# A change to a kernel

A Trainium2 kernel in raw Bass. Each change is traced through the code before it is run; then its result is given, and at the end why.

## The inputs

The reference program's inputs, by name, type and shape:

~~~text
x: float32 [8, 256, 1024]
ctx_4096: float32 [8, 256, 1024]
L0_attn_q_weight: float32 [1024, 1024]
L0_attn_q_scale: float32 [1024]
L0_attn_k_weight: float32 [256, 1024]
L0_attn_k_scale: float32 [256]
L0_attn_v_weight: float32 [256, 1024]
L0_attn_v_scale: float32 [256]
L0_attn_o_weight: float32 [1024, 1024]
L0_attn_o_scale: float32 [1024]
L0_xattn_Wq_d: float32 [1024, 128]
L0_xattn_W_qk: float32 [128, 1024]
L0_xattn_Wkv_d: float32 [1024, 64]
L0_xattn_Wv_u: float32 [64, 1024]
L0_ffn_U1: float32 [1024, 256]
L0_ffn_V1: float32 [256, 5504]
L0_ffn_U2: float32 [2752, 256]
L0_ffn_V2: float32 [256, 1024]
L0_ffn_b1: float32 [5504]
L0_ffn_b2: float32 [1024]
~~~

## The kernel

This version passes the check below. Parts that the changes do not touch are left out, as marked.

~~~python
from contextlib import ExitStack
import concourse.bass as bass
from concourse import mybir
F32 = mybir.dt.float32
F32R = mybir.dt.float32r
F16 = mybir.dt.float16
ALU = mybir.AluOpType
ACT = mybir.ActivationFunctionType
AX = mybir.AxisListType
BATCH, SEQ, D = 8, 256, 1024
P = 128
TOK = BATCH * SEQ
KB = D // P
GT = 512
NG = TOK // GT
TILES = GT // P
GB = GT // SEQ
QT = SEQ // P
HEADS, KV_HEADS = 32, 8
HD = D // HEADS
REP = HEADS // KV_HEADS
KVD = KV_HEADS * HD
KT = KVD // P
UH = GB * REP
HP = REP // 2
SUB = 3 * HD
XH, XD = 16, 64
XPAIRS = XH // 2
LQ = 128
XUH = GB * 2
INTER, RANK = 2752, 256
RB = RANK // P
FB = (INTER + P - 1) // P
FLAST = INTER - (FB - 1) * P
CB = 4
CHUNKS = (FB + CB - 1) // CB
LN_EPS = 1e-5
SIGN_EPS = 1e-8
PASSES = ((0, 0), (0, 1), (1, 0))
AHEAD = 3
LEAD = 2 * UH
Q_STACKS = 4
GROUP_HEADS = KV_HEADS * UH
SELF_UNITS = NG * KV_HEADS
SELF_HEADS = SELF_UNITS * UH
ON_SCALAR = (1, 3, 5, 7)
PT_RING, FOLD_RING = 8, 4
QB, VB, OB = KB, KB + KT, KB + 2 * KT
NSC = OB + KB
def attention_order(first, heads, side, lead):
    order = []
# ... lines 52 to 98 left out
    order = [("ones",), ("scales",), row(0), ("wload", QB), row(1), row(2), row(3), ("scales_out",)]
# ... lines 100 to 113 left out
        def put(i, *piece, side=side):
            side.setdefault(i, []).extend(piece)
# ... lines 116 to 223 left out
def z_turn(g, i):
    return [("turn", "z", g, i // 2, i % 2), ("split", "z", g, i // 2, i % 2)]
# ... lines 226 to 231 left out
    order = [("xg_load", 0, j) for j in range(XPAIRS)]
# ... lines 233 to 261 left out
                side.setdefault(10 + 2 * i, []).append(z_turn(0, i))
            for i, at in enumerate((5, 15)):
                side.setdefault(at, []).append([("u1_load", i)])
                side.setdefault(at + 6, []).append([("u1_split", i)])
                side.setdefault(at + 10, []).append([("u1_rest", i)])
        body, late = attention_order(g * XPAIRS * XUH, XPAIRS * XUH, side, lead)
        order += body
    return order + late
def ffn_order():
    order = [("u2_zero",), ("iw_load", 0), ("b1_load",), ("iw_load", 1)]
    down = lambda g, i: [("down", g, i // 2, i % 2)] + ([("down_out", g, i // 2)] if i % 2 else [])
    for i in range(2 * RB):
        order += down(0, i)
        if i == 1:
            order += [("b2_load",), ("iw", 0, 0)]
    order += [("iw", 0, 1), ("b1",), ("b1_out",)]
    for g in range(NG):
        plan = {f: [] for f in range(FB)}
        if g:
            for i in range(2 * TILES):
                plan[i + 1].append([("y", g - 1, i), ("y_out", g - 1, i)])
                if i in (1, 3):
                    plan[i + 2].append([("y_load", g - 1, i // 2 + 2)])
        if g + 1 < NG:
            for i, f in enumerate((5, 6, 7, 11)):
                plan[f].append([("load", "z", g + 1, i)])
                plan[f + 1].append([("norm", "z", g + 1, i)])
            for i in range(2 * TILES):
                plan[i + 9].append(z_turn(g + 1, i))
            for i in range(2 * RB):
                plan[i + 17].append(down(g + 1, i))
        if g == 0:
            for c in range(2, CHUNKS):
                plan[CB * (c - 2)].insert(0, [("iw_load", c)])
            for i in range(RB):
                plan[3 + CB * i].append([("v2_load", i)])
        plan[FB - 2].append([("y_load", g, 0)])
        plan[FB - 1].append([("y_load", g, 1)])
        if g == NG - 1:
            plan[FB - 1] += [[("y_load", g, 2)], [("y_load", g, 3)]]
        for f in range(FB):
            order.append(("dw", g, f))
            if f + 2 < FB:
                order.append(("iw", g, f + 2))
            elif g + 1 < NG:
                order.append(("iw", g + 1, f + 2 - FB))
            order.append(("gu", g, f))
            order += [piece[0] for piece in plan[f]]
            if f:
                order.append(("z", g, f - 1))
            for piece in plan[f]:
                order += piece[1:]
        order += [("z", g, FB - 1), ("z_out", g)]
    for i in range(2 * TILES):
        order += [("y", NG - 1, i), ("y_out", NG - 1, i)]
    return order
ORDER = self_order() + [("phase", 2)] + cross_order() + [("phase", 3)] + ffn_order()
BANKED = {"scales": "scales_out", "sturn": "sevac", "turn": "split", "row_v": "row_v_out", "row_o": "row_o_out",
          "k": "k_out", "v": "v_out", "q": "q_out", "top": "top_out", "o": "o_out", "lowq": "lowq_out",
          "lowkv": "lowkv_out", "xq": "xq_out", "vup": "vup_out", "xfin": "xfin_out", "b1": "b1_out",
          "down": "down_out", "y": "y_out"}
CHUNKED = ("q", "o", "down", "lowkv")
# ... lines 324 to 332 left out
        elif step[0] in back:
# ... lines 334 to 338 left out
def ordinals(*kinds):
    return {step: i for i, step in enumerate(s for s in ORDER if s[0] in kinds)}
def row_buffers():
    out, before, last, count = {}, {}, {}, {"xin": 0, "xres": 0}
# ... lines 343 to 348 left out
        elif step[0] in ("o_load", "v2_load") or step in (("u1_load", 0), ("raw_load", 1)):
# ... lines 350 to 358 left out
        before[step] = last.get((ring, b))
        last[ring, b] = step
    return out, before
BANK_USE, LENT = bank_uses()
ROWS, ROWS_BEFORE = row_buffers()
SPLIT = ordinals("split")
NORM = ordinals("norm")
BN_OF = {}
# ... lines 367 to 369 left out
ON_VECTOR = [("y", 0, m) for m in range(TILES)]
POOL_NORM = {s: i for i, s in enumerate(s for s in NORM if s[1:] not in ON_VECTOR)}
SIGN = ordinals("sign")
EVAC_SIGN = ordinals("sevac")
STACK = ordinals("k_out", "q_out")
XSTACK = ordinals("xq_out")
STORES = {}
# ... lines 377 to 382 left out
    def __init__(self, eng):
        self.eng, self.met = eng, {}
    def wait_ge(self, sem, value):
        if self.met.get(id(sem), 0) < value:
            self.eng.wait_ge(sem, value)
            self.met[id(sem)] = value
def as_f32(a):
    return a.bitcast(F32) if a.dtype == F32R else a
def build_program(nc, x, ctx_in, wq, qs, wk, ks, wv, vs, wo, os_, wq_d, w_qk, wkv_d, wv_u,
                  u1, v1, u2, v2, b1, b2, out):
    ctx = ExitStack()
    def sb(name, shape, dt, where=ctx):
        return where.enter_context(nc.sbuf_tensor(name, shape, dt))
    def semaphore(name):
        return ctx.enter_context(nc.semaphore(name))
    x1 = nc.dram_tensor("x1_scratch", [TOK, D], F32, kind="Internal").ap()
    x2 = nc.dram_tensor("x2_scratch", [TOK, D], F32, kind="Internal").ap()
# ... lines 400 to 428 left out
    OT = [sb("attnT_hi", [P, KB, GT], F16, mem), sb("attnT_lo", [P, KB, GT], F16, mem)]
# ... lines 430 to 441 left out
    PT = wide[0:PT_RING]
    prob, probT = wide[0:3], wide[3:9]
    mem = ExitStack()
    hi_lo = lambda name, shape: [sb(f"{name}_{n}", shape, F32R, mem) for n in ("hi", "lo")]
# ... lines 446 to 463 left out
    u2_all = sb("u2_all", [P, FB, RANK], F32, mem)
    zT = [sb(f"zT_{n}", [P, RB, GT], F32R, mem) for n in ("hi", "lo")]
    hT3 = [sb(f"hT3_{n}", [P, KB, GT], F32R, mem) for n in ("hi", "lo")]
    u1s = [sb(f"u1_{n}", [P, KB, RANK], F32R, mem) for n in ("hi", "lo")]
    v2s = [sb(f"v2_{n}", [P, RB, D], F32R, mem) for n in ("hi", "lo")]
    v1_all = sb("v1_all", [P, RB, 2, INTER], F32, mem)
    v1s = [[sb(f"v1_{n}{i}", [P, 2, RB, P], F32R, mem) for n in ("hi", "lo")] for i in range(3)]
    u2s = [[sb(f"u2_{n}{i}", [P, RB, P], F32R, mem) for n in ("hi", "lo")] for i in range(3)]
    pT = [[sb(f"pT{i}_{n}", [P, RB, GT], F32R, mem) for n in ("hi", "lo")] for i in range(2)]
    inner = [sb(f"inner{i}", [P, GT], F32, mem) for i in range(2)]
    inner_hl = [sb(f"inner_hl{i}", [P, 2, GT], F32R, mem) for i in range(2)]
    b1c = sb("b1_cols", [P, 2 * FB], F32, mem)
    b2_all = sb("b2_all", [P, D], F32, mem)
    mem.close()
    b1_rows = inner[1]
    bank = [ctx.enter_context(nc.psum_tensor(f"bank{i}", [P, GT], F32)) for i in range(8)]
    tops, tiles, mixed, summed = bank[0:2], bank[2:4], bank[4], bank[5]
    scores, turned, attn, proj = bank[0:3], bank[3:5], bank[5], bank[6:8] + bank[4:6]
    z_banks = bank[4:6]
    names = ("consts scale_landed scale_mixed scale_cols abs chan mean_dve sign sign_set diag row_set "
             "row_copied ln_stat ln_pow ln_done y_applied split_hi split_lo stack_hi stack_lo v_set "
             "v_norm ones_set pre_scored pre_maxed top_hi top_lo tiled tile_exped folded mixed mix_copied summed sum_turned "
             "recip recip_set attn_out attn_hi attn_lo o_dve scored maxed exped flipped valued "
             "raw_vu raw_hi raw_lo cq_hi cq_lo ckv_hi ckv_lo xstack_hi xstack_lo "
             "xv_dve xv_act xrecip xcopied xnormed xadded "
             "u2_zero b1_zero b1_landed b1_set b2_landed u1_hi u1_lo p_hi p_lo v2_hi v2_lo "
             "iw_zero iw_hi iw_lo dw_hi dw_lo gate_up silu inner inner_hi inner_lo z_done z_hi z_lo y_dve").split()
    sem = {n: semaphore(n) for n in names}
    proj_full = [semaphore(f"proj{i}_full") for i in range(4)]
    evacuated = [semaphore(f"turned{i}_evacuated") for i in range(2)]
    landed = {"xin": [semaphore(f"xin{i}_landed") for i in range(3)],
              "xres": [semaphore(f"x_res{i}_landed") for i in range(2)]}
    stored = [semaphore(f"x_res{i}_stored") for i in range(2)]
    top_stacked = [semaphore(f"top_rows{i}_stacked") for i in range(2)]
    stacked = [semaphore(f"hi_lo{i}_stacked") for i in range(2)]
    xstacked = [semaphore(f"xhi_lo{i}_stacked") for i in range(2)]
    xg_landed = [semaphore(f"x_group{j}_landed") for j in range(XPAIRS)]
    x2_stored = [semaphore(f"x2_stored{j}") for j in range(XPAIRS)]
    iw_landed = [semaphore(f"inner_weights{c}_landed") for c in range(CHUNKS)]
    last_stored = [semaphore(f"last_out_stored{m}") for m in range(TILES)]
    def bank_of(*out_step):
        b, use, _ = BANK_USE[out_step]
        return proj[b], proj_full[b], use
# ... lines 507 to 513 left out
        if kind in ("row_v_out", "row_o_out"):
            return sem["row_copied"], 1 if kind == "row_v_out" else at[0] + 2
        if kind in ("k_out", "q_out"):
# ... lines 517 to 534 left out
            return sem["b1_set"], 1
        if kind == "down_out":
            return sem["p_lo"], RB * at[0] + at[1] + 1
        return sem["y_dve"], 2 * (at[0] * 2 * TILES + at[1]) + 2
    def bank_free(e, *out_step):
        giver = BANK_USE[out_step][2]
        if giver:
            e.wait_ge(*copied_out(*giver))
    def row_of(*load_step):
        ring, b, use = ROWS[load_step]
        return row_tile[ring][b], landed[ring][b], 16 * (use + 1)
# ... lines 546 to 552 left out
            return sem["u1_lo"], load[1] + 1
# ... lines 554 to 556 left out
            return sem["v2_lo"], load[1] + 1
        return stored[ROWS[load][1]], 16 * STORES[load]
    def normed(step):
        if step[1:] in ON_VECTOR:
            return sem["y_applied"], step[3] + 1
        return sem["ln_done"], POOL_NORM[step] + 1
    def self_rows_used(e):
        _, full, use = bank_of("q_out", NG - 1, KV_HEADS - 1)
        e.wait_ge(full, use + 1)
    def query_stacks_used(e):
        uses = NG * (KT + KB) // 2
        for b in range(2):
            e.wait_ge(stacked[b], 48 * uses)
        e.wait_ge(sem["tiled"], SELF_HEADS - UH)
    def x1_ready(e, g):
        for m in range(TILES):
            e.wait_ge(*released(("o_load", g, m)))
    def turned_into(ph):
        return hT if ph == "x" else hT3 if ph == "z" else actT[ph]
    def group_turned(e, ph, g):
        e.wait_ge(sem["split_lo"], max(SPLIT["split", ph, g, m, 1] for m in range(TILES)) + 1)
    def rows_low(e):
        for kind in ("lowq_out", "lowkv_out"):
            _, full, use = bank_of(kind, NG - 1)
            e.wait_ge(full, use + 1)
    def turned_free(e, ph, g):
        if ph == "z" and g == 0:
            rows_low(e)
        if ph == "c" and g == 0:
            self_rows_used(e)
        if ph == "y" and g == 0:
            query_stacks_used(e)
        if g:
            last_use = {"x": ("q_out", g - 1, KV_HEADS - 1), "y": ("lowq_out", g - 1), "c": ("lowkv_out", g - 1),
                        "z": ("down_out", g - 1, RB - 1)}[ph]
            _, full, use = bank_of(*last_use)
            e.wait_ge(full, use + 1)
    def x_sums_of(n):
        b, r = divmod(n % XUH, 2)
        return [row_sums[n // XUH % 3][:, b * QT + a, r:r + 1] for a in range(QT)]
    def head_of(n):
        U, i = divmod(n, UH)
        return (*divmod(U, KV_HEADS), *divmod(i, REP))
    def weight_rows(idx):
        if idx < VB:
            tile = rows(wq, idx) if idx < QB else rows(wk, idx - QB)
            return tile.rearrange("(i d) n -> d i n", d=HD)
        if idx < OB:
            return rows(wv, idx - VB)
        return rows(wo, idx - OB)
    def sign_home(idx):
        return sWo[:, :, (idx - OB) * P:(idx - OB + 1) * P] if idx >= OB else sW[:, :, idx * P:(idx + 1) * P]
    def inner_gu(f, n):
        return v1_all[:, :, :, f * P:f * P + n].rearrange("p r s n -> p s r n")
    RAW_SPLIT = {1: 2, 0: 3, 2: 4, 3: 5}
    ROW_FIRST = {"v": (VB, KT), "o": (OB, KB)}
    row_numbers = {("v", 0): 0, ("o", 0): 1, ("o", 1): 2}
    diag_first = {("v", 0): 0, ("o", 0): KT, ("o", 1): KT + 4}
    def tensor_program(e):
        pe = e.eng
        for kind, *at in ORDER:
            if kind == "scales":
                J, full, use = bank_of("scales_out")
                e.wait_ge(sem["consts"], 3)
# ... lines 621 to 695 left out
            elif kind == "pre":
                n = at[0]
                g, tq, b, r = head_of(n)
                U = n // UH
# ... lines 700 to 709 left out
            elif kind == "top":
                U = at[0]
# ... lines 712 to 759 left out
            elif kind == "score":
                n = at[0]
                U = n // XUH
                g, j = divmod(U, XPAIRS)
                b, r = divmod(n % XUH, 2)
                S = scores[n % 3]
# ... lines 766 to 866 left out
            elif kind == "xfin":
                U = at[0]
# ... lines 869 to 874 left out
            elif kind == "b1":
                J, full, use = bank_of("b1_out")
                e.wait_ge(sem["b1_landed"], 64)
                bank_free(e, "b1_out")
                pe.transpose(J[:, 0:2 * FB], b1_rows[0:2 * FB, 0:P], ident[0:2 * FB, 0:2 * FB]).then_inc(full, 1)
            elif kind == "down":
                g, r, c = at
                J, full, use = bank_of("down_out", g, r)
                if c == 0:
                    group_turned(e, "z", g)
                    e.wait_ge(sem["u1_lo"], 2)
                    bank_free(e, "down_out", g, r)
                for kb in range(4 * c, 4 * c + 4):
                    for wp, ap in PASSES:
                        t = pe.matmul(J[:, :], u1s[wp][:, kb, r * P:(r + 1) * P], hT3[ap][:, kb, :],
                                      start=kb == 0 and (wp, ap) == (0, 0), stop=kb == KB - 1 and wp == 1)
                if c == 1:
                    t.then_inc(full, 1)
            elif kind == "gu":
                g, f = at
                W = g * FB + f
                e.wait_ge(sem["iw_lo"], W + 1)
                e.wait_ge(sem["p_lo"], RB * (g + 1))
                for s in range(2):
                    G = bank[(2 * W + s) % 4]
                    if W > 1:
                        e.wait_ge(sem["silu"] if s == 0 else sem["inner"], W - 1)
                    for r in range(RB):
                        for wp, ap in PASSES:
                            t = pe.matmul(G[:, :], v1s[W % 3][wp][:, s, r, :], pT[g % 2][ap][:, r, :],
                                          start=r == 0 and (wp, ap) == (0, 0), stop=r == RB - 1 and wp == 1)
                    t.then_inc(sem["gate_up"], 1)
            elif kind == "z":
                g, f = at
                W = g * FB + f
                e.wait_ge(sem["inner_lo"], W + 1)
                e.wait_ge(sem["dw_lo"], W + 1)
                if f == 0 and g:
                    e.wait_ge(sem["z_lo"], RB * g)
                for r in range(RB):
                    for wp, ap in PASSES:
                        t = pe.matmul(z_banks[r][:, :], u2s[W % 3][wp][:, r, :], inner_hl[W % 2][:, ap, :],
                                      start=f == 0 and (wp, ap) == (0, 0), stop=f == FB - 1 and wp == 1,
                                      skip_group_check=True)
                t.then_inc(sem["z_done"], 1)
            elif kind == "y":
                g, i = at
                m, n = divmod(i, 2)
                J, full, use = bank_of("y_out", g, i)
                e.wait_ge(sem["z_lo"], RB * (g + 1))
                e.wait_ge(sem["v2_lo"], RB)
                bank_free(e, "y_out", g, i)
                for r in range(RB):
# ... lines 928 to 931 left out
    def scalar_program(e):
        act = e.eng
        for kind, *at in ORDER:
            if kind == "abs":
# ... lines 936 to 939 left out
                if k > 1:
                    before = [s for s in SIGN if SIGN[s] == k - 2][0]
                    _, full, use = bank_of("sevac", before[1])
                    e.wait_ge(full, use + 1)
                act.activation(sg[k % 2][:, :], w[:, :], ACT.Abs, accum_out=abs_sum[:, idx:idx + 1]).then_inc(
                    sem["abs"], 1)
            elif kind == "sign":
# ... lines 947 to 949 left out
                e.wait_ge(sem["abs"], k + 1)
                act.activation(sg[k % 2][:, :], w[:, :], ACT.Sign).then_inc(sem["sign"], 1)
            elif kind == "split":
                ph, g, m, half = at
# ... lines 954 to 956 left out
                e.wait_ge(full, use + 1)
                act.activation(hi, J[:, :].rearrange("p (k n) -> p k n", k=4), ACT.Copy).then_inc(sem["split_hi"], 1)
            elif kind in ("k_out", "q_out"):
                J, full, use = bank_of(kind, *at)
# ... lines 961 to 964 left out
                if s > 1:
                    e.wait_ge(stacked[s % 2], 48 * (s // 2))
                act.activation(hl[s % 2][:, 0, :], J[:, :], ACT.Copy, scale=chan[:, idx:idx + 1]).then_inc(
                    sem["stack_hi"], 1)
            elif kind == "top_out":
                U = at[0]
# ... lines 971 to 982 left out
            elif kind == "mix_out":
                U = at[0]
# ... lines 985 to 988 left out
            elif kind == "exp":
                n = at[0]
                U = n // XUH
# ... lines 992 to 1025 left out
            elif kind in ("lowq_out", "lowkv_out"):
# ... lines 1027 to 1029 left out
                if kind == "lowq_out":
                    if g == 0:
                        e.wait_ge(sem["summed"], GB * SELF_UNITS)
                    if g:
                        _, full, use = bank_of("xq_out", g - 1, XPAIRS - 1)
                        e.wait_ge(full, use + 1)
                    act.activation(cq[:, 0, :], J[:, :], ACT.Copy).then_inc(sem["cq_hi"], 1)
                else:
                    if g == 0:
                        e.wait_ge(sem["sign_set"], NSC)
                    if g > 1:
                        e.wait_ge(sem["scored"], (g - 1) * XPAIRS * XUH)
                    act.activation(ckv[g % 2][:, 0, :], J[:, :], ACT.Copy).then_inc(sem["ckv_hi"], 1)
            elif kind == "xq_out":
                J, full, use = bank_of("xq_out", *at)
# ... lines 1045 to 1048 left out
                else:
                    e.wait_ge(sem["summed"], GB * SELF_UNITS)
                    e.wait_ge(sem["mixed"], GB * SELF_UNITS)
                act.activation(xhl[s % 2][:, 0, :], J[:, :], ACT.Copy, scale=XD ** -0.5).then_inc(sem["xstack_hi"], 1)
            elif kind == "vup_out" and at[1] % 2:
                g, i = at
# ... lines 1055 to 1060 left out
            elif kind == "xcopy":
                U = at[0]
                e.wait_ge(sem["valued"], (U + 1) * GB)
                if U > 1:
                    _, full, use = bank_of("xfin_out", U - 2)
                    e.wait_ge(full, use + 1)
                act.activation(OTs[U % 2][:, :], attn[:, :], ACT.Copy).then_inc(sem["xcopied"], 1)
            elif kind == "v2_load":
                i = at[0]
                buf, land, count = row_of("v2_load", i)
                e.wait_ge(land, count)
                act.activation(v2s[0][:, i, :], buf[:, :], ACT.Copy).then_inc(sem["v2_hi"], 1)
            elif kind == "down_out":
                g, r = at
                J, full, use = bank_of("down_out", g, r)
                e.wait_ge(full, use + 1)
                if g > 1:
                    e.wait_ge(sem["gate_up"], 2 * FB * (g - 1))
                act.activation(pT[g % 2][0][:, r, :], J[:, :], ACT.Copy).then_inc(sem["p_hi"], 1)
            elif kind == "iw":
                g, f = at
                W = g * FB + f
                n = P if f < FB - 1 else FLAST
                e.wait_ge(iw_landed[f // CB], iw_total(f // CB))
                if W > 2:
                    e.wait_ge(sem["gate_up"], 2 * (W - 2))
                if n < P:
                    e.wait_ge(sem["iw_zero"], 2 * (g + 1))
                act.activation(v1s[W % 3][0][:, :, :, 0:n], inner_gu(f, n), ACT.Copy).then_inc(sem["iw_hi"], 1)
            elif kind == "dw":
                g, f = at
                W = g * FB + f
                e.wait_ge(iw_landed[f // CB], iw_total(f // CB))
                if W > 2:
                    e.wait_ge(sem["z_done"], W - 2)
                if f == FB - 1:
                    e.wait_ge(sem["u2_zero"], 1)
                act.activation(u2s[W % 3][0][:, :, :], u2_all[:, f, :].rearrange("p (r n) -> p r n", r=RB),
                               ACT.Copy).then_inc(sem["dw_hi"], 1)
            elif kind == "gu":
                g, f = at
                W = g * FB + f
                a = inner[W % 2]
                e.wait_ge(sem["gate_up"], 2 * W + 1)
                e.wait_ge(sem["b1_set"], 1)
                if W > 1:
                    e.wait_ge(sem["inner_lo"], W - 1)
                act.activation(a[:, :], bank[2 * W % 4][:, :], ACT.Silu, bias=b1c[:, f:f + 1]).then_inc(sem["silu"], 1)
                e.wait_ge(sem["inner"], W + 1)
                if W > 1:
                    e.wait_ge(sem["z_done"], W - 1)
                act.activation(inner_hl[W % 2][:, 0, :], a[:, :], ACT.Copy).then_inc(sem["inner_hi"], 1)
            elif kind == "z_out":
                g = at[0]
                e.wait_ge(sem["z_done"], FB * (g + 1))
                if g:
                    _, full, use = bank_of("y_out", g - 1, 2 * TILES - 1)
                    e.wait_ge(full, use + 1)
                for r in range(RB):
                    act.activation(zT[0][:, r, :], z_banks[r][:, :], ACT.Copy).then_inc(sem["z_hi"], 1)
    def iw_total(c):
        return 16 * (3 if (c + 1) * CB * P <= INTER else 4)
    def phase_done(e, phase):
        if phase == 2:
            e.wait_ge(sem["attn_lo"], SELF_UNITS)
            e.wait_ge(sem["attn_out"], SELF_UNITS)
            e.wait_ge(sem["o_dve"], 2 * 2 * TILES * NG)
            e.wait_ge(sem["mixed"], SELF_UNITS * GB)
            e.wait_ge(sem["summed"], SELF_UNITS * GB)
        else:
            e.wait_ge(sem["xadded"], NG * XPAIRS)
            e.wait_ge(sem["xnormed"], NG * XPAIRS)
            for j in range(XPAIRS):
                e.wait_ge(x2_stored[j], 16 * NG)
    def vector_program(e):
        dve = e.eng
        for kind, *at in ORDER:
# ... lines 1138 to 1146 left out
            elif kind == "abs":
# ... lines 1148 to 1150 left out
                e.wait_ge(sem["abs"], k + 1)
                dve.tensor_scalar(s_mean[:, c], abs_sum[:, c], 1.0 / D, SIGN_EPS, ALU.mult, ALU.max).then_inc(
                    sem["mean_dve"], 1)
                e.wait_ge(sem["mean_dve"], k + 1)
                e.wait_ge(sem["scale_cols"], 1)
                dve.scalar_tensor_tensor(chan[:, c], s_mean[:, c], HD ** -0.5 if idx < QB else 1.0, sc[:, c],
                                         ALU.mult, ALU.mult).then_inc(sem["chan"], 1)
            elif kind == "sevac":
                J, full, use = bank_of("sevac", *at)
# ... lines 1160 to 1250 left out
            elif kind == "pre":
                n = at[0]
                g, tq, b, r = head_of(n)
                U = n // UH
# ... lines 1255 to 1260 left out
            elif kind == "top_out":
                U = at[0]
# ... lines 1263 to 1267 left out
            elif kind == "sum_turn":
                U = at[0]
# ... lines 1270 to 1276 left out
            elif kind == "recip_turn":
                U = at[0]
# ... lines 1279 to 1353 left out
            elif kind == "xend":
                U = at[0]
# ... lines 1356 to 1359 left out
            elif kind == "xfin_out":
                U = at[0]
# ... lines 1362 to 1372 left out
            elif kind == "u1_rest":
                i = at[0]
                buf, land, count = row_of("u1_load", i)
                e.wait_ge(sem["u1_hi"], i + 1)
                dve.tensor_tensor(u1s[1][:, 4 * i:4 * i + 4, :], buf[:, :].rearrange("p (k n) -> p k n", k=4),
                                  u1s[0][:, 4 * i:4 * i + 4, :].bitcast(F32), ALU.subtract).then_inc(sem["u1_lo"], 1)
            elif kind == "b1_out":
                J, full, use = bank_of("b1_out")
                e.wait_ge(full, use + 1)
                dve.tensor_copy(b1c[:, :], J[:, 0:2 * FB]).then_inc(sem["b1_set"], 1)
            elif kind == "v2_load":
                i = at[0]
                buf, land, count = row_of("v2_load", i)
                e.wait_ge(sem["v2_hi"], i + 1)
                dve.tensor_tensor(v2s[1][:, i, :], buf[:, :], v2s[0][:, i, :].bitcast(F32),
                                  ALU.subtract).then_inc(sem["v2_lo"], 1)
            elif kind == "down_out":
                g, r = at
                J, full, use = bank_of("down_out", g, r)
                e.wait_ge(sem["p_hi"], RB * g + r + 1)
                t = dve.tensor_tensor(pT[g % 2][1][:, r, :], J[:, :], pT[g % 2][0][:, r, :].bitcast(F32),
                                      ALU.subtract)
                t.then_inc(sem["p_lo"], 1)
            elif kind == "dw":
                g, f = at
                W = g * FB + f
                e.wait_ge(sem["dw_hi"], W + 1)
                dve.tensor_tensor(u2s[W % 3][1][:, :, :], u2_all[:, f, :].rearrange("p (r n) -> p r n", r=RB),
                                  u2s[W % 3][0][:, :, :].bitcast(F32), ALU.subtract).then_inc(sem["dw_lo"], 1)
            elif kind == "gu":
                g, f = at
                W = g * FB + f
                a, b = inner[W % 2], inner_hl[W % 2]
                e.wait_ge(sem["gate_up"], 2 * W + 2)
                e.wait_ge(sem["silu"], W + 1)
                dve.scalar_tensor_tensor(a[:, :], bank[(2 * W + 1) % 4][:, :], b1c[:, FB + f:FB + f + 1], a[:, :],
                                         ALU.add, ALU.mult).then_inc(sem["inner"], 1)
                e.wait_ge(sem["inner_hi"], W + 1)
                dve.tensor_tensor(b[:, 1, :], a[:, :], b[:, 0, :].bitcast(F32), ALU.subtract).then_inc(
                    sem["inner_lo"], 1)
            elif kind == "z_out":
                g = at[0]
                for r in range(RB):
                    e.wait_ge(sem["z_hi"], RB * g + r + 1)
                    dve.tensor_tensor(zT[1][:, r, :], z_banks[r][:, :], zT[0][:, r, :].bitcast(F32),
                                      ALU.subtract).then_inc(sem["z_lo"], 1)
            elif kind == "y_out":
                g, i = at
# ... lines 1421 to 1425 left out
                e.wait_ge(land, count)
                e.wait_ge(sem["b2_landed"], 16)
                dve.tensor_tensor(xs, xs, b2_all[:, n * GT:(n + 1) * GT], ALU.add).then_inc(sem["y_dve"], 1)
                e.wait_ge(full, use + 1)
                e.wait_ge(sem["y_dve"], 2 * j + 1)
                t = dve.tensor_tensor(xs, J[:, :], xs, ALU.add)
                t.then_inc(sem["y_dve"], 1)
    def gpsimd_program(e):
        pool = e.eng
        pool.memset(ident[:, :], 0.0).then_inc(sem["consts"], 1)
        e.wait_ge(sem["consts"], 1)
        pool.affine_select(out=ident[:, :], in_=ident[:, :], compare_op=ALU.not_equal, fill=1.0, base=0,
                           pattern=[[-1, P]], channel_multiplier=1).then_inc(sem["consts"], 1)
        e.wait_ge(sem["consts"], 2)
        pool.tensor_copy(ident16[:, :], ident[:, :]).then_inc(sem["consts"], 1)
        pool.memset(ones[:, :], 1.0).then_inc(sem["consts"], 1)
        pool.memset(neg_half[:, :], -0.5).then_inc(sem["consts"], 1)
        for kind, *at in ORDER:
            if kind == "tile" and at[0] % 2:
# ... lines 1445 to 1448 left out
                pool.tensor_tensor(fold[f % FOLD_RING][:, :], PT[2 * f % PT_RING][:, :], PT[(2 * f + 1) % PT_RING][:, :],
                                   ALU.add).then_inc(sem["folded"], 1)
            elif kind == "norm":
                k = NORM[(kind, *at)]
# ... lines 1453 to 1455 left out
                e.wait_ge(sem["consts"], 5)
                pool.tensor_tensor(st[:, 15:16], st[:, 14:15], neg_half[:, :], ALU.pow).then_inc(sem["ln_pow"], 1)
                if tuple(at) not in ON_VECTOR:
                    e.wait_ge(sem["ln_pow"], k + 1)
                    pool.tensor_scalar(buf[:, :], buf[:, :], st[:, 12:13], st[:, 15:16], ALU.add, ALU.mult).then_inc(
                        sem["ln_done"], 1)
            elif kind == "finish":
                U = at[0]
# ... lines 1464 to 1466 left out
                e.wait_ge(sem["attn_lo"], U)
                pool.tensor_tensor(OTn[:, :], OTs_self[U % 2][:, :], R_sb[:, :], ALU.mult).then_inc(sem["attn_out"], 1)
                e.wait_ge(sem["attn_out"], U + 1)
                if g and tq == 0:
                    _, full, use = bank_of("o_out", g - 1, 2 * TILES - 1)
                    e.wait_ge(full, use + 1)
                pool.tensor_scalar(OT[0][:, tq, :], OTn[:, :], 1.0, 0.0, ALU.mult, ALU.add).then_inc(
                    sem["attn_hi"], 1)
                e.wait_ge(sem["attn_hi"], U + 1)
                pool.tensor_tensor(OT[1][:, tq, :], OTn[:, :], OT[0][:, tq, :], ALU.subtract).then_inc(
                    sem["attn_lo"], 1)
            elif kind == "phase":
                phase_done(e, at[0])
            elif kind == "xfin_out":
                U = at[0]
                g, j = divmod(U, XPAIRS)
                xs = xg[:, :, j * P:(j + 1) * P]
                e.wait_ge(sem["xnormed"], U + 1)
                e.wait_ge(xg_landed[j], 16 * (g + 1))
                pool.tensor_tensor(xs, xs, tmp[U % 2][:, :].rearrange("p (a n) -> p a n", a=TILES),
                                   ALU.add).then_inc(sem["xadded"], 1)
            elif kind == "u2_zero":
                pool.memset(u2_all[:, FB - 1, :], 0.0).then_inc(sem["u2_zero"], 1)
            elif kind == "b1_load":
                pool.memset(b1_rows[0:2 * FB, 0:P], 0.0).then_inc(sem["b1_zero"], 1)
            elif kind == "u1_split":
                i = at[0]
                buf, land, count = row_of("u1_load", i)
                rows_low(e)
                e.wait_ge(land, count)
                pool.tensor_scalar(u1s[0][:, 4 * i:4 * i + 4, :], buf[:, :].rearrange("p (k n) -> p k n", k=4),
                                   1.0, 0.0, ALU.mult, ALU.add).then_inc(sem["u1_hi"], 1)
            elif kind == "iw":
                g, f = at
                W = g * FB + f
                n = P if f < FB - 1 else FLAST
                if n < P:
                    if W > 2:
                        e.wait_ge(sem["gate_up"], 2 * (W - 2))
                    for a in v1s[W % 3]:
                        pool.memset(a[:, :, :, :].bitcast(F32), 0.0).then_inc(sem["iw_zero"], 1)
                hi, lo = v1s[W % 3]
                e.wait_ge(sem["iw_hi"], W + 1)
                pool.tensor_tensor(lo[:, :, :, 0:n], inner_gu(f, n), hi[:, :, :, 0:n].bitcast(F32),
                                   ALU.subtract).then_inc(sem["iw_lo"], 1)
    def sync_program(e):
        sp = e.eng
        reload = []
        for kind, *at in ORDER:
            if kind == "scales":
                for src, n, to in ((qs, KB, 0), (ks, KT, QB), (vs, KT, VB), (os_, KB, OB)):
                    sp.dma_start(sc_rows[to:to + n, :], src.rearrange("(a b) -> a b", b=P)).then_inc(
                        sem["scale_landed"], 16)
            elif kind in ("wload", "load", "o_load", "u1_load", "v2_load", "y_load"):
# ... lines 1521 to 1524 left out
                if kind == "wload":
                    sp.dma_start(buf[:, :], weight_rows(at[0])).then_inc(land, 16)
                elif kind == "load":
                    ph, g, m = at
# ... lines 1529 to 1533 left out
                    src = {"x": x, "y": x1, "c": ctx_in, "z": x2}[ph]
                    sp.dma_start(buf[:, :], rows(src, g * TILES + m)).then_inc(land, 16)
                elif kind == "o_load":
                    sp.dma_start(buf[:, :], rows(x, at[0] * TILES + at[1])).then_inc(land, 16)
                elif kind == "u1_load":
                    i = at[0]
                    sp.dma_start(buf[:, :].rearrange("p (k n) -> p k n", k=4),
                                 u1[i * 4 * P:(i + 1) * 4 * P, :].rearrange("(k p) n -> p k n", p=P)).then_inc(land, 16)
                elif kind == "v2_load":
                    sp.dma_start(buf[:, :], rows(v2, at[0])).then_inc(land, 16)
                else:
                    for j in range(XPAIRS):
                        e.wait_ge(x2_stored[j], 16 * (at[0] + 1))
                    sp.dma_start(buf[:, :], rows(x2, at[0] * TILES + at[1])).then_inc(land, 16)
            elif kind == "k_out":
                g, kt = at
# ... lines 1550 to 1553 left out
                for part, homes in ((0, (0, 1)), (1, (2,))):
                    e.wait_ge(sem["stack_hi"] if part == 0 else sem["stack_lo"], s + 1)
                    for a in homes:
                        sp.dma_start(kst[a * HD:(a + 1) * HD, kt * (P // HD):(kt + 1) * (P // HD), :].bitcast(F32),
                                     b[:, part, :].bitcast(F32)).then_inc(stacked[s % 2], 16)
            elif kind == "q_out":
                g, tq = at
                U = g * KV_HEADS + tq
# ... lines 1562 to 1570 left out
            elif kind == "top_out":
                U = at[0]
# ... lines 1573 to 1586 left out
            elif kind == "raw_load":
# ... lines 1588 to 1598 left out
                elif i == 2:
                    sp.dma_start(buf[:, :], w_qk).then_inc(land, 16)
                else:
                    sp.dma_start(buf[0:XD, :], wv_u).then_inc(land, 16)
                    sp.dma_start(buf[XD:P, :], wv_u).then_inc(sem["raw_vu"], 16)
            elif kind == "xg_load":
                g, j = at
                x1_ready(e, g)
                sp.dma_start(xg[:, :, j * P:(j + 1) * P], cols(x1, g, j)).then_inc(xg_landed[j], 16)
            elif kind == "xq_out":
                g, j = at
# ... lines 1610 to 1615 left out
                for part in range(2):
                    e.wait_ge(sem["xstack_hi"] if part == 0 else sem["xstack_lo"], s + 1)
                    for r in range(2):
                        sp.dma_start(st[part * XD:(part + 1) * XD, r, :].bitcast(F32),
                                     b[r * XD:(r + 1) * XD, part, :].bitcast(F32)).then_inc(xstacked[s % 2], 16)
            elif kind == "xfin_out":
                U = at[0]
                g, j = divmod(U, XPAIRS)
                e.wait_ge(sem["xadded"], U + 1)
                sp.dma_start(cols(x2, g, j), xg[:, :, j * P:(j + 1) * P]).then_inc(x2_stored[j], 16)
                for rg, rj in reload:
                    e.wait_ge(x2_stored[rj], 16 * rg)
                    x1_ready(e, rg)
                    sp.dma_start(xg[:, :, rj * P:(rj + 1) * P], cols(x1, rg, rj)).then_inc(xg_landed[rj], 16)
                reload = [(g + 1, j)] if g + 1 < NG else []
            elif kind == "iw_load":
                c = at[0]
                c0, c1 = c * CB * P, min(INTER, (c + 1) * CB * P)
                f1 = c1 // P
                for half in range(2):
                    sp.dma_start(v1_all[:, :, half, c0:c1],
                                 v1[:, half * INTER + c0:half * INTER + c1].rearrange("(r p) n -> p r n", p=P)
                                 ).then_inc(iw_landed[c], 16)
                sp.dma_start(u2_all[:, c * CB:f1, :],
                             u2[c0:f1 * P, :].rearrange("(f p) n -> p f n", p=P)).then_inc(iw_landed[c], 16)
                if f1 * P < c1:
                    e.wait_ge(sem["u2_zero"], 1)
                    sp.dma_start(u2_all[0:FLAST, FB - 1, :], u2[f1 * P:c1, :]).then_inc(iw_landed[c], 16)
            elif kind == "b1_load":
                e.wait_ge(sem["b1_zero"], 1)
                for i in range(2):
                    sp.dma_start(b1_rows[i * FB:i * FB + FB - 1, 0:P],
                                 b1[i * INTER:i * INTER + (FB - 1) * P].rearrange("(a b) -> a b", b=P)
                                 ).then_inc(sem["b1_landed"], 16)
                    sp.dma_start(b1_rows[i * FB + FB - 1:i * FB + FB, 0:FLAST],
                                 b1[i * INTER + (FB - 1) * P:(i + 1) * INTER].rearrange("(a b) -> a b", a=1)
                                 ).then_inc(sem["b1_landed"], 16)
            elif kind == "b2_load":
                sp.dma_start(b2_all[:, :], b2.rearrange("(o n) -> o n", o=1).to_broadcast([P, D])).then_inc(
                    sem["b2_landed"], 16)
            elif kind == "y_out" and at[1] % 2:
                g, i = at
                m = i // 2
                j = g * 2 * TILES + i
                buf, land, count = row_of("y_load", g, m)
                e.wait_ge(sem["y_dve"], 2 * j + 2)
                if g == NG - 1:
                    sp.dma_start(rows(out, g * TILES + m), buf[:, :]).then_inc(last_stored[m], 16)
                else:
                    sp.dma_start(rows(out, g * TILES + m), buf[:, :]).then_inc(stored[ROWS["y_load", g, m][1]], 16)
        for b in range(2):
            e.wait_ge(stored[b], 16 * max(STORES[s] for s in STORES if ROWS[s][1] == b and s[:2] != ("y_load", NG - 1)))
        for m in range(TILES):
            e.wait_ge(last_stored[m], 16)
    with nc.Block() as block:
        @block.sync
        def _(eng):
            sync_program(Port(eng))
        @block.tensor
        def _(eng):
            tensor_program(Port(eng))
        @block.scalar
        def _(eng):
            scalar_program(Port(eng))
        @block.vector
        def _(eng):
            vector_program(Port(eng))
        @block.gpsimd
        def _(eng):
            gpsimd_program(Port(eng))
    ctx.close()
_INS = ["x", "ctx_4096", "L0_attn_q_weight", "L0_attn_q_scale", "L0_attn_k_weight", "L0_attn_k_scale",
# ... lines 1688 to 1690 left out
def kernel(**inputs):
# ... lines 1692 to 1696 left out
    for name in _INS:
# ... lines 1698 to 1701 left out
        args.append(nc.dram_tensor(f"in_{name}", a.shape, mybir.dt.from_np(a.dtype), kind="ExternalInput").ap())
    args.append(nc.dram_tensor("out", (TOK, D), F32, kind="ExternalOutput").ap())
# ... lines 1704 to 1707 left out
~~~

## The check

Each version is built for the chip and then run in the instruction-level simulator with its race detector on. The run must end, and the outputs must be finite and agree with the reference within bounds. A version can fail by a data race, a semaphore race, a deadlock, NaN or inf, wrong values, a read of memory that it has not written, or a refusal by the build. The simulator fills memory that was never written with NaN and refuses most reads of bytes that still belong to an earlier tile.

## Change 1, to the kernel above

~~~diff
--- before.py
+++ after.py
@@ -268,7 +268,7 @@
         order += body
     return order + late
 def ffn_order():
-    order = [("u2_zero",), ("iw_load", 0), ("b1_load",), ("iw_load", 1)]
+    order = [("iw_load", 0), ("b1_load",), ("iw_load", 1)]
     down = lambda g, i: [("down", g, i // 2, i % 2)] + ([("down_out", g, i // 2)] if i % 2 else [])
     for i in range(2 * RB):
         order += down(0, i)
@@ -279,9 +279,9 @@
         plan = {f: [] for f in range(FB)}
         if g:
             for i in range(2 * TILES):
-                plan[i + 1].append([("y", g - 1, i), ("y_out", g - 1, i)])
+                plan[i + 2].append([("y", g - 1, i), ("y_out", g - 1, i)])
                 if i in (1, 3):
-                    plan[i + 2].append([("y_load", g - 1, i // 2 + 2)])
+                    plan[i + 3].append([("y_load", g - 1, i // 2 + 2)])
         if g + 1 < NG:
             for i, f in enumerate((5, 6, 7, 11)):
                 plan[f].append([("load", "z", g + 1, i)])
@@ -309,9 +309,11 @@
             order += [piece[0] for piece in plan[f]]
             if f:
                 order.append(("z", g, f - 1))
+            elif g:
+                order += [("z", g - 1, FB - 1), ("z_out", g - 1)]
             for piece in plan[f]:
                 order += piece[1:]
-        order += [("z", g, FB - 1), ("z_out", g)]
+    order += [("z", NG - 1, FB - 1), ("z_out", NG - 1)]
     for i in range(2 * TILES):
         order += [("y", NG - 1, i), ("y_out", NG - 1, i)]
     return order
@@ -486,8 +488,8 @@
              "recip recip_set attn_out attn_hi attn_lo o_dve scored maxed exped flipped valued "
              "raw_vu raw_hi raw_lo cq_hi cq_lo ckv_hi ckv_lo xstack_hi xstack_lo "
              "xv_dve xv_act xrecip xcopied xnormed xadded "
-             "u2_zero b1_zero b1_landed b1_set b2_landed u1_hi u1_lo p_hi p_lo v2_hi v2_lo "
-             "iw_zero iw_hi iw_lo dw_hi dw_lo gate_up silu inner inner_hi inner_lo z_done z_hi z_lo y_dve").split()
+             "b1_zero b1_landed b1_set b2_landed u1_hi u1_lo p_hi p_lo v2_hi v2_lo "
+             "iw_hi iw_lo dw_hi dw_lo gate_up silu up_set inner inner_hi inner_lo z_done z_hi z_lo y_dve").split()
     sem = {n: semaphore(n) for n in names}
     proj_full = [semaphore(f"proj{i}_full") for i in range(4)]
     evacuated = [semaphore(f"turned{i}_evacuated") for i in range(2)]
@@ -608,6 +610,9 @@
         return sWo[:, :, (idx - OB) * P:(idx - OB + 1) * P] if idx >= OB else sW[:, :, idx * P:(idx + 1) * P]
     def inner_gu(f, n):
         return v1_all[:, :, :, f * P:f * P + n].rearrange("p r s n -> p s r n")
+    def inner_home(W, part):
+        a = v1s[W % 3][part]
+        return a[:, :, :, :] if W % FB < FB - 1 else a[:, 0, :, :].rearrange("p r (s n) -> p s r n", s=2)
     RAW_SPLIT = {1: 2, 0: 3, 2: 4, 3: 5}
     ROW_FIRST = {"v": (VB, KT), "o": (OB, KB)}
     row_numbers = {("v", 0): 0, ("o", 0): 1, ("o", 1): 2}
@@ -895,7 +900,8 @@
                 W = g * FB + f
                 e.wait_ge(sem["iw_lo"], W + 1)
                 e.wait_ge(sem["p_lo"], RB * (g + 1))
-                for s in range(2):
+                halves = 2 if f < FB - 1 else 1
+                for s in range(halves):
                     G = bank[(2 * W + s) % 4]
                     if W > 1:
                         e.wait_ge(sem["silu"] if s == 0 else sem["inner"], W - 1)
@@ -903,7 +909,7 @@
                         for wp, ap in PASSES:
                             t = pe.matmul(G[:, :], v1s[W % 3][wp][:, s, r, :], pT[g % 2][ap][:, r, :],
                                           start=r == 0 and (wp, ap) == (0, 0), stop=r == RB - 1 and wp == 1)
-                    t.then_inc(sem["gate_up"], 1)
+                    t.then_inc(sem["gate_up"], 2 // halves)
             elif kind == "z":
                 g, f = at
                 W = g * FB + f
@@ -912,7 +918,7 @@
                 if f == 0 and g:
                     e.wait_ge(sem["z_lo"], RB * g)
                 for r in range(RB):
-                    for wp, ap in PASSES:
+                    for wp, ap in PASSES if f < FB - 1 else ((0, 0), (1, 0)):
                         t = pe.matmul(z_banks[r][:, :], u2s[W % 3][wp][:, r, :], inner_hl[W % 2][:, ap, :],
                                       start=f == 0 and (wp, ap) == (0, 0), stop=f == FB - 1 and wp == 1,
                                       skip_group_check=True)
@@ -1084,17 +1090,13 @@
                 e.wait_ge(iw_landed[f // CB], iw_total(f // CB))
                 if W > 2:
                     e.wait_ge(sem["gate_up"], 2 * (W - 2))
-                if n < P:
-                    e.wait_ge(sem["iw_zero"], 2 * (g + 1))
-                act.activation(v1s[W % 3][0][:, :, :, 0:n], inner_gu(f, n), ACT.Copy).then_inc(sem["iw_hi"], 1)
+                act.activation(inner_home(W, 0), inner_gu(f, n), ACT.Copy).then_inc(sem["iw_hi"], 1)
             elif kind == "dw":
                 g, f = at
                 W = g * FB + f
                 e.wait_ge(iw_landed[f // CB], iw_total(f // CB))
                 if W > 2:
                     e.wait_ge(sem["z_done"], W - 2)
-                if f == FB - 1:
-                    e.wait_ge(sem["u2_zero"], 1)
                 act.activation(u2s[W % 3][0][:, :, :], u2_all[:, f, :].rearrange("p (r n) -> p r n", r=RB),
                                ACT.Copy).then_inc(sem["dw_hi"], 1)
             elif kind == "gu":
@@ -1105,11 +1107,13 @@
                 e.wait_ge(sem["b1_set"], 1)
                 if W > 1:
                     e.wait_ge(sem["inner_lo"], W - 1)
-                act.activation(a[:, :], bank[2 * W % 4][:, :], ACT.Silu, bias=b1c[:, f:f + 1]).then_inc(sem["silu"], 1)
+                n = P if f < FB - 1 else FLAST
+                act.activation(a[0:n, :], bank[2 * W % 4][0:n, :], ACT.Silu, bias=b1c[0:n, f:f + 1]).then_inc(
+                    sem["silu"], 1)
                 e.wait_ge(sem["inner"], W + 1)
                 if W > 1:
                     e.wait_ge(sem["z_done"], W - 1)
-                act.activation(inner_hl[W % 2][:, 0, :], a[:, :], ACT.Copy).then_inc(sem["inner_hi"], 1)
+                act.activation(inner_hl[W % 2][0:n, 0, :], a[0:n, :], ACT.Copy).then_inc(sem["inner_hi"], 1)
             elif kind == "z_out":
                 g = at[0]
                 e.wait_ge(sem["z_done"], FB * (g + 1))
@@ -1119,7 +1123,7 @@
                 for r in range(RB):
                     act.activation(zT[0][:, r, :], z_banks[r][:, :], ACT.Copy).then_inc(sem["z_hi"], 1)
     def iw_total(c):
-        return 16 * (3 if (c + 1) * CB * P <= INTER else 4)
+        return 16 * (3 if (c + 1) * CB * P <= INTER else 5)
     def phase_done(e, phase):
         if phase == 2:
             e.wait_ge(sem["attn_lo"], SELF_UNITS)
@@ -1404,6 +1408,18 @@
                 W = g * FB + f
                 a, b = inner[W % 2], inner_hl[W % 2]
                 e.wait_ge(sem["gate_up"], 2 * W + 2)
+                if f == FB - 1:
+                    up = inner[(W + 1) % 2][0:FLAST, :]
+                    e.wait_ge(sem["inner_hi"], W)
+                    e.wait_ge(sem["silu"], W + 1)
+                    dve.tensor_scalar(up, bank[2 * W % 4][FLAST:P, :], b1c[FLAST:P, FB + f:FB + f + 1], None,
+                                      ALU.add).then_inc(sem["up_set"], 1)
+                    e.wait_ge(sem["up_set"], g + 1)
+                    dve.tensor_tensor(a[0:FLAST, :], up, a[0:FLAST, :], ALU.mult).then_inc(sem["inner"], 1)
+                    e.wait_ge(sem["inner_hi"], W + 1)
+                    dve.tensor_tensor(b[FLAST:P, 0, :], a[0:FLAST, :], as_f32(b[0:FLAST, 0, :]),
+                                      ALU.subtract).then_inc(sem["inner_lo"], 1)
+                    continue
                 e.wait_ge(sem["silu"], W + 1)
                 dve.scalar_tensor_tensor(a[:, :], bank[(2 * W + 1) % 4][:, :], b1c[:, FB + f:FB + f + 1], a[:, :],
                                          ALU.add, ALU.mult).then_inc(sem["inner"], 1)
@@ -1485,8 +1501,6 @@
                 e.wait_ge(xg_landed[j], 16 * (g + 1))
                 pool.tensor_tensor(xs, xs, tmp[U % 2][:, :].rearrange("p (a n) -> p a n", a=TILES),
                                    ALU.add).then_inc(sem["xadded"], 1)
-            elif kind == "u2_zero":
-                pool.memset(u2_all[:, FB - 1, :], 0.0).then_inc(sem["u2_zero"], 1)
             elif kind == "b1_load":
                 pool.memset(b1_rows[0:2 * FB, 0:P], 0.0).then_inc(sem["b1_zero"], 1)
             elif kind == "u1_split":
@@ -1500,14 +1514,8 @@
                 g, f = at
                 W = g * FB + f
                 n = P if f < FB - 1 else FLAST
-                if n < P:
-                    if W > 2:
-                        e.wait_ge(sem["gate_up"], 2 * (W - 2))
-                    for a in v1s[W % 3]:
-                        pool.memset(a[:, :, :, :].bitcast(F32), 0.0).then_inc(sem["iw_zero"], 1)
-                hi, lo = v1s[W % 3]
                 e.wait_ge(sem["iw_hi"], W + 1)
-                pool.tensor_tensor(lo[:, :, :, 0:n], inner_gu(f, n), hi[:, :, :, 0:n].bitcast(F32),
+                pool.tensor_tensor(inner_home(W, 1), inner_gu(f, n), as_f32(inner_home(W, 0)),
                                    ALU.subtract).then_inc(sem["iw_lo"], 1)
     def sync_program(e):
         sp = e.eng
@@ -1639,15 +1647,16 @@
                 sp.dma_start(u2_all[:, c * CB:f1, :],
                              u2[c0:f1 * P, :].rearrange("(f p) n -> p f n", p=P)).then_inc(iw_landed[c], 16)
                 if f1 * P < c1:
-                    e.wait_ge(sem["u2_zero"], 1)
-                    sp.dma_start(u2_all[0:FLAST, FB - 1, :], u2[f1 * P:c1, :]).then_inc(iw_landed[c], 16)
+                    for a in range(2):
+                        sp.dma_start(u2_all[a * FLAST:(a + 1) * FLAST, FB - 1, :], u2[f1 * P:c1, :]).then_inc(
+                            iw_landed[c], 16)
             elif kind == "b1_load":
                 e.wait_ge(sem["b1_zero"], 1)
                 for i in range(2):
                     sp.dma_start(b1_rows[i * FB:i * FB + FB - 1, 0:P],
                                  b1[i * INTER:i * INTER + (FB - 1) * P].rearrange("(a b) -> a b", b=P)
                                  ).then_inc(sem["b1_landed"], 16)
-                    sp.dma_start(b1_rows[i * FB + FB - 1:i * FB + FB, 0:FLAST],
+                    sp.dma_start(b1_rows[i * FB + FB - 1:i * FB + FB, i * FLAST:(i + 1) * FLAST],
                                  b1[i * INTER + (FB - 1) * P:(i + 1) * INTER].rearrange("(a b) -> a b", a=1)
                                  ).then_inc(sem["b1_landed"], 16)
             elif kind == "b2_load":
~~~

### Trace

1. The diff by hunk.
 - `ffn_order` head: `("u2_zero",)` leaves the order.
 - `plan`: `y`/`y_out` move from slot i+1 to i+2, and two `y_load` from i+2 to i+3.
 - Loop: `z(g-1, 21)` and `z_out(g-1)` move into group g at f = 0; only the last group's pair stays at the end.
 - Semaphores: `u2_zero` and `iw_zero` go, `up_set` comes.
 - `inner_home`: for f = 21 gate and up weights are packed into `v1s[..][:, 0]`.
 - PE `gu`: one half for f = 21, `gate_up` += 2. PE `z`: two passes for f = 21.
 - ACT `iw`, `dw`, `gu`: no zero waits; partitions 0:64 for f = 21.
 - `iw_total`: 5 DMAs in the last chunk.
 - DVE `gu`: a new branch with `up` in the other `inner` tile.
 - Pool: memsets removed. SP: `u2` tail loaded twice; b1 up tail placed at columns 64:128.

2. Constants. FB = 22, FLAST = 2752 - 21*128 = 64, CHUNKS = 6. For c = 5: c0 = 2560, c1 = 2752, f1 = 21. DMAs: two halves of `v1`, one for u2 block 20, two tails, so 5*16 = 80. `iw_total(5)`: 6*512 = 3072 > 2752 gives 80. For c = 4: 2560 <= 2752 gives 48, with three DMAs. The counts agree.

3. Is all of `u2_all[:, 21, :]` written without the memset? The tails fill 0:64 and 64:128 with u2 rows 2688:2752, and `dw` waits on 80. Did the memset also hold back SP from reused memory? Before chunk 5, SP passes `e.wait_ge(sem["b1_zero"], 1)`, which Pool increments after `phase_done(3)`. Chunk 0 had no such wait before either, and its position relative to real loads is the same. Closed.

4. Packing. `a[:, 0, :, :]` is [128, 2, 128]; `"p r (s n) -> p s r n"` with s = 2 gives [128, 2, 2, 64], the shape of `inner_gu(21, 64)`. Stationary columns 0:64 are gate, 64:128 are up. ACT writes hi, Pool reads it through `as_f32` and writes lo. Half `[:, 1]` is not read by the single-half matmul, so stale or unwritten bytes there do not matter. Slot reuse: ACT waits `gate_up` 2*(W-2), meaning `gu(W-3)` finished; that implies its `iw_lo`. Pool's write follows `iw_hi`. Closed.

5. `gate_up`. `2 // halves` is 2 when halves = 1, so each W still totals 2(W+1). ACT waits 2W+1, DVE 2W+2; both are met only by that final matmul. The Trainium skill says compute semaphores increment by 1, given as a brief constraint rather than as a described refusal; `then_inc` takes a value, yet every earlier compute increment printed is 1. A small residual build risk.

6. PSUM reuse around W = 21 (bank 2W%4 = 2). Its earlier user is W = 19, and PE waits `silu` >= 20. Now the next user, W = 23 (g = 1, f = 1), s = 0: it waits only `silu` >= 22, while DVE also reads bank 2, partitions 64:128, for `up`. Is that read ordered before PE's overwrite? The order for f = 0 is `gu(1,0)`, heads, `z(0,21)`, `z_out(0)`; then f = 1 brings `gu(1,1)`. PE therefore waits in `z(0,21)` on `inner_lo` >= 22 first, and DVE increments that only after `up_set`. The moved z still precedes `gu(1,1)`, so this closes. ACT against DVE in bank 2: the DVE read waits `silu` >= 22. Bank 3 for W = 23 waits `inner` >= 22, given by the mult.

7. `up = inner[(W+1) % 2][0:64]`, for W = 21 `inner[0]`. Earlier users: W = 20. ACT's copy is closed by `inner_hi` >= 21. DVE's own `inner_lo` subtraction for W = 20 also reads `inner[0]`, with no semaphore before the overwrite. Could the write overtake the read? Both are on VectorE, whose queue is strict FIFO; between them DVE runs the `dw(0,21)` subtraction. The skill's stale-data warning concerns read-after-write, where the earlier writer lags; here an earlier reader is followed by a later writer, with another op and a `gate_up`/`silu` wait between. The order rests on the in-order datapath rather than on a semaphore, so a little doubt remains about the detector.
 Next user: `silu(22)` writes `inner[0]`, waiting `inner_lo` >= 21 only. ACT has meanwhile waited `inner` >= 22 in `gu(21)` before its `inner_hi`, and `inner` comes from the mult that reads `up`. Closed.

8. New DVE operands. `tensor_scalar` reads one PSUM tensor at partition 64 with pointer `b1c[64:128]`, writes SBUF at 0. The mult follows `up_set` >= g+1, its inputs both start in quadrant 0. The subtraction reads `a[0:64]` and `b[0:64, 0]`, both quadrant 0, so the skill's different-quadrant hang does not apply, and writes `b[64:128, 0]`. Bias: b1 row FB+21 columns 64:128 transposes to `b1c[64:128, 43]`, exactly what is read; gate uses `b1c[0:64, 21]`.

9. `z(.., 21)`: moving `inner_hl[..][:, 0]` holds hi at 0:64 and lo at 64:128; both weight rows are copies. Passes (0,0) and (1,0) give (u2 hi + u2 lo)*(hi + lo), the full product. All 128 rows are freshly written. Overwrite of `b[64:128, 0]`: ACT waited `z_done` >= W-1 before `inner_hi`, and DVE waits `inner_hi`. Stop comes with wp = 1.

10. Does the z move deadlock? At g = 1, W = 22: ACT `dw` waits `z_done` 20, `gu` waits 21; `z(0,20)` was issued at f = 21. ACT then `z_out(0)` waits 22, supplied by `z(0,21)` after `gu(1,0)` on PE, needing `inner_lo` 22 from the previous slot. `z(1,0)` follows `gu(1,1)` and waits `z_lo` 2; ACT and DVE reach `z_out(0)` before their f = 1 work. The z banks are not overwritten early. `dw(1,1)` waits 21. A middle group repeats it; the end pair runs after the last loop. No cycle.

11. Moved y. `y(g-1, 0)` at f = 2 follows `z_out` at f = 0. `y_out(.,1)` at f = 3 precedes `y_load(.,2)` at 4; `y_out(.,3)` at 5 precedes `y_load(.,3)` at 6; first uses are f = 6 and 8. Now y 7 shares f = 9 with `z_turn` 0: heads y 7, turn 0, then `y_out` 7, split 0. Two banks open at once; banks 6 and 7 exist, y 6 having been copied out at f = 8. `bank_uses` and `row_buffers` are partly left out, but they derive from `ORDER`, and `bank_free` waits on the giver.

12. Weighing. No certain fault appears. The riskiest new access is DVE's read of bank 2 partitions 64:128, closed by `e.wait_ge(sem["inner_lo"], W + 1)` in the z placed before `gu(g,1)`. Residual doubts are the same-engine overwrite of `up`, the increment of 2 and the unseen bank assignment. The forecast is a pass.

Verdict before the run: it passes the check (chance of passing: 83 in 100).

### Result

The version failed with a data race.

~~~text
RaceCondition: Single-core race (core 0)
WRITE(inner0) without proper synchronization with prior op READ(inner0) which is DVE instruction #1281, but this WRITE is only synchronized with DVE instructions through #1280.
Prior Instruction I-16154 : DVE TensorTensor wait:S[inner_hi]>=21 out=[dt.float32r@inner_hl0_set+512:[[1024, 128], [1, 512]]] in=[dt.float32@inner0_set:[[512, 128], [1, 512]], dt.float32@inner_hl0_set:[[1024, 128], [1, 512]]] op=AluOpType.subtract  update:S[inner_lo]++1
Current Instruction I-16161 : DVE TensorScalarPtr wait:S[silu]>=22 out=[dt.float32@inner0_set:[[512, 64], [1, 512]]] in=[dt.float32@bank2_set+32768:[[512, 64], [1, 512]], dt.float32@b1_cols_set+2859:[[44, 64], [1, 1]]] op0=AluOpType.add reverse0=False op1=AluOpType.bypass reverse1=False apply_transpose=False is_tensor_scalar_addr=False is_scalar_tensor_tensor=False is_tensor_tensor_scan=False negate_second_output=False  update:S[up_set]++1
~~~

## Trying a fix

Step 7 found it: I-16154, DVE #1281, is W = 20's `inner_lo` subtraction reading `inner0`; I-16161 overwrites it for `up`, synchronized through #1280 only. Queue order is insufficient. The branch must wait for `inner_lo` >= W, which replaces its `inner_hi` >= W wait, already met at W = 20.

~~~diff
--- before.py
+++ after.py
@@ -1411,5 +1411,5 @@
                 if f == FB - 1:
                     up = inner[(W + 1) % 2][0:FLAST, :]
-                    e.wait_ge(sem["inner_hi"], W)
+                    e.wait_ge(sem["inner_lo"], W)
                     e.wait_ge(sem["silu"], W + 1)
                     dve.tensor_scalar(up, bank[2 * W % 4][FLAST:P, :], b1c[FLAST:P, FB + f:FB + f + 1], None,
~~~

At W = 21 the wait asks for 21 increments of `inner_lo`, and the twenty-first belongs to I-16154, earlier in the same queue, so it closes the overwrite without a cycle. In later groups W also equals the number of earlier subtractions. What remains is whatever the stopped run had not reached: the moved `z_out` and `y` steps from g = 1, whose bank assignment is left out, and the values of the packed block. These traced cleanly, so a pass is likely. Chance of passing: 87 in 100.

The patched version passed the check.

The run confirms that the wait on `inner_lo` closes the race, and that the moved `z_out` and `y` steps and the packed block pass the check with it; the patched version was not run on a chip. The patch cures the fault with a real order and keeps the whole change. The printed lines show no other place to mend.

## Why change 1 failed

By the message, DVE program order is not synchronization. Before the change, only Silu began a new `inner` use in the block loop, behind `e.wait_ge(sem["inner_lo"], W - 1)`.

On a chip only the checker would likely object. The Trainium skill's VectorE model holds an instruction that changes input start quadrant until all earlier Vector instructions finish. I-16161 reads `b1_cols` from partition 64, just after the `dw` subtraction's SBUF inputs at partition 0. Not run.

The trace in hindsight. Step 7 found the exact pair and noted "with no semaphore before the overwrite", then let it go on the FIFO queue, an intervening op and "a `gate_up`/`silu` wait between". Step 12 ranked it as a residual doubt. The forecast of a pass rested on in-order issue on one engine satisfying the race detector, which step 7 itself doubted a little.

Tracing the counts would have shown otherwise: `silu` >= 22 and `gate_up` >= 44 reach back only to `inner_lo` >= 20 (PE issues `gu` for W = 21 before the z for W = 20), and `inner_hi` >= 21 is also what the subtraction waits for. The neighbouring code shows the pattern: DVE waits on its own `up_set` and on its own `y_dve`.

Step 5's doubt about an increment of 2 did not materialise: the patched version keeps it and passes.

To carry over. When a change lends a buffer to a new writer on a compute engine, check that its waits (directly or through a chain of other waits) or an explicit drain cover the completion of every earlier read of the bytes it overwrites, even on the same engine; a semaphore that the reader itself waits for does not show that the reader finished.
